# A change to a kernel

A Trainium2 kernel in raw Bass. Each change is traced through the code before it is run; then its result is given, and at the end why.

## The inputs

From the reference program:

~~~python
kernel_name = 'mk_gnn_preln_d2_gnn_r32_0f3869'
~~~

The reference program's inputs, by name, type and shape:

~~~text
x: float32 [3125, 64]
src: int32 [53125]
dst: int32 [53125]
edge_attr_16: float32 [53125, 16]
L0_gnn_W0: float32 [64, 64]
L0_gnn_b0: float32 [64]
L0_gnn_W1: float32 [64, 64]
L0_gnn_b1: float32 [64]
L0_gnn_W2: float32 [64, 64]
L0_gnn_b2: float32 [64]
L1_gnn_W_att1: float32 [144, 144]
L1_gnn_b_att1: float32 [144]
L1_gnn_W_att2: float32 [1, 144]
L1_gnn_b_att2: float32 [1]
L1_gnn_W_lin: float32 [64, 64]
L1_gnn_b_lin: float32 [64]
L1_gnn_W_ih: float32 [192, 64]
L1_gnn_b_ih: float32 [192]
L1_gnn_W_hh: float32 [192, 64]
L1_gnn_b_hh: float32 [192]
~~~

## The kernel

This version passes the check below. Parts that the changes do not touch are left out, as marked.

~~~python
import concourse.bass as bass
from concourse import mybir
from contextlib import ExitStack
F32 = mybir.dt.float32
BF16 = mybir.dt.bfloat16
F16 = mybir.dt.float16
I32 = mybir.dt.int32
ALU = mybir.AluOpType
ACT = mybir.ActivationFunctionType
AX = mybir.AxisListType
P = 128
N, D, ED, E = 3125, 64, 16, 53125
H1 = 2 * D + ED
# ... lines 14 to 18 left out
T = -(-E // P)
LAST_P = E // T
LAST_E = E - LAST_P * T
PAIR = 2 * P
NG = (E + NB * (PAIR - 1)) // PAIR
NG += NG % 4 and 4 - NG % 4
TT = 2 * NG
A_PART = (0, 0, 0, 1, 1, 1, 2, 2)
W_PART = (0, 1, 2, 0, 1, 2, 0, 1)
REC = 2 + len(A_PART) * ED // 2
TRASH = P * TT
WIN = 512
AC = NB * P
ACOLS = NB * AC + WIN
HW = H1 + 1
QL = HW + D
BIG = 2.0 ** 100
EPS = 1e-5
SPLIT3 = (0, 1, 2)
class Chain:
    def __init__(self, eng, sem, base=0):
        self.eng, self.sem, self.base, self.n = eng, sem, base, 0
    def link(self, ins):
        self.n += 1
        ins.then_inc(self.sem, 1)
        self.eng.wait_ge(self.sem, self.base + self.n)
    def step(self, idx, per):
# ... lines 46 to 53 stand in the diff
        step(i, i % unroll, lambda l, i=i: 0 <= i - l < count)
    if loops:
        with eng.Fori(0, loops) as r:
            for u in range(unroll):
                step(r * unroll + (head + u), u, lambda l: True)
    for i in range(head + loops * unroll, count + lag):
        step(i, i % unroll, lambda l, i=i: 0 <= i - l < count)
def node_parts():
    return (0, BN - BN % 16), (BN - BN % 16, BN)
def known(i):
    return isinstance(i, int)
def gnn_kernel(nc, x, src, dst, attr, w_gcn, b_gcn, w_att1t, b_att1, w_att2, b_att2, w_lint, b_lin,
               w_iht, b_ih, w_hht, b_hh, eye, upper, part_mask, out, dbg=None):
    dbg = dbg or {}
    table = nc.dram_tensor("edge_records", [TRASH + P, REC], F32, kind="Internal").ap()
    qtable = nc.dram_tensor("target_rows", [NB * P, QL], F32, kind="Internal").ap()
    with ExitStack() as ctx:
        def sb(name, shape, dt=F32):
            return ctx.enter_context(nc.sbuf_tensor(name, shape, dt))
        keep = dict(
            ident=sb("ident", [P, P]), identb=sb("identb", [P, P], BF16),
            upper=sb("upper_tri", [P, P]), ones=sb("ones", [P, P]), onesb=sb("onesb", [P, 1], BF16),
            iota=sb("iota_cols", [P, WIN], F16),
            x=sb("x_nodes", [P, NB, D]), h=sb("h_nodes", [P, NB, D]),
            bin_row=sb("bin_row", [1, NG + 8]),
            dinv=sb("dinv", [P, NB + 1]),
            wg=sb("w_gcn_sb", [D, 3, D]), bg=sb("b_gcn_sb", [P, 3, D]),
# ... lines 81 to 89 left out
def layernorm_relu(nc, v, ch, xin, hout, tmp, sq, st, eps_std_wait, sqrt_ready):
    ch.link(nc.vector.tensor_reduce(st[:, 0, :], xin, AX.X, ALU.add))
    ch.link(nc.vector.tensor_scalar(st[:, 0, :], st[:, 0, :], 1.0 / D, None, ALU.mult))
    ch.link(nc.vector.tensor_tensor(tmp, xin, st[:, 0, :].unsqueeze(2).to_broadcast([P, NB, D]), ALU.subtract))
    ch.link(nc.vector.tensor_tensor(sq, tmp, tmp, ALU.mult))
    ch.link(nc.vector.tensor_reduce(st[:, 1, :], sq, AX.X, ALU.add))
    nc.vector.tensor_scalar(st[:, 1, :], st[:, 1, :], 1.0 / D, EPS, ALU.mult, ALU.add).then_inc(sqrt_ready, 1)
    v.wait_ge(eps_std_wait, 1)
    ch.link(nc.vector.reciprocal(st[:, 3, :], st[:, 2, :]))
    ch.link(nc.vector.tensor_tensor(sq, tmp, st[:, 3, :].unsqueeze(2).to_broadcast([P, NB, D]), ALU.mult))
    ch.link(nc.vector.tensor_scalar(hout, sq, 0.0, None, ALU.max))
def rank_and_scatter(nc, ctx, keep, x, src, dst, attr, w_gcn, b_gcn, eye, upper, table, dbg):
    def sb(name, shape, dt=F32):
        return ctx.enter_context(nc.sbuf_tensor(name, shape, dt))
    def sem(name):
        return ctx.enter_context(nc.semaphore(name))
    UN = 16
    HALF = UN // 2
# ... lines 108 to 113 left out
    ring = sb("record_ring", [P, 2, HALF, REC])
    ring_i = sb("row_ring", [P, 2, HALF], I32)
    gate = sb("gate", [1, 2])
    with ExitStack() as c1:
# ... lines 118 to 128 left out
        hot = sb1("bin_hot", [P, NB, T])
# ... lines 130 to 138 left out
        pad = sb1("pad_records", [P, TT // 8, REC])
# ... lines 140 to 158 left out
        def edge_parts(dst_tile, dram, per):
# ... lines 160 to 164 left out
            rest = rest.unsqueeze(0)
            return [(dst_tile[0:main], full[0:main]), (dst_tile[main:LAST_P], full[main:LAST_P]),
                    (dst_tile[LAST_P:P, 0:LAST_E], rest)]
        with nc.Block() as block:
# ... lines 169 to 183 left out
            def _(act):
                act.dma_start(keep["ident"][:], eye).then_inc(loaded_const, 16)
# ... lines 186 to 193 left out
                nc.scalar.activation(keep["identb"][:], keep["ident"][:], ACT.Copy).then_inc(copied, 1)
# ... lines 195 to 198 left out
            def _(pool):
# ... lines 200 to 203 left out
                nc.gpsimd.iota(iota_b[:], [[1, NB]], base=0, channel_multiplier=0, allow_small_or_imprecise_dtypes=True)
                nc.gpsimd.iota(eidx[:], [[1, T]], base=0, channel_multiplier=T, allow_small_or_imprecise_dtypes=True)
                nc.gpsimd.iota(iota_g[:], [[1, NG]], base=0, channel_multiplier=0, allow_small_or_imprecise_dtypes=True)
                nc.gpsimd.iota(keep["iota"][:], [[1, WIN]], base=0, channel_multiplier=0,
# ... lines 208 to 218 left out
            def _(v):
# ... lines 220 to 226 left out
                nc.vector.tensor_scalar(int_a[:], src_i[:], float(DIV), None, ALU.mult)
                ch.link(nc.vector.tensor_scalar(int_b[:], dst_i[:], float(DIV), None, ALU.mult))
# ... lines 229 to 231 left out
                nc.vector.scalar_tensor_tensor(lo_f[:], f_a[:], float(-BN), src_i[:], ALU.mult, ALU.add)
                nc.vector.tensor_copy(dst_bin[:], int_b[:])
                nc.vector.scalar_tensor_tensor(dst_lo[:], int_b[:], float(-BN), dst_i[:], ALU.mult, ALU.add)
                nc.vector.scalar_tensor_tensor(dst_f[:], int_b[:], float(P - BN), dst_i[:], ALU.mult, ALU.add)
                v.wait_ge(pool_made, 1)
                ch.link(nc.vector.tensor_tensor(hot[:], f_a[:].unsqueeze(1).to_broadcast([P, NB, T]),
                                                iota_b[:].unsqueeze(2).to_broadcast([P, NB, T]), ALU.is_equal))
                hot2, cum2 = (a[:].rearrange("p b t -> p (b t)") for a in (hot, cum))
                ch.link(nc.vector.tensor_tensor_scan(cum2, hot2, hot2, 0.0, ALU.add, ALU.max))
                ch.link(nc.vector.tensor_copy(ends[:, 1:NB + 1], cum[:, :, T - 1]))
                nc.vector.tensor_tensor(cnt[:], ends[:, 1:NB + 1], ends[:, 0:NB], ALU.subtract).then_inc(counted, 1)
                v.wait_ge(prefixed, 1)
                ch.link(nc.vector.tensor_scalar(tot_i[:], ps_total[:], float(PAIR - 1), None, ALU.add))
                ch.link(nc.vector.tensor_scalar(tot_i[:], tot_i[:], 8, None, ALU.logical_shift_right))
                ch.link(nc.vector.tensor_copy(pairs[:], tot_i[:]))
                ch.link(nc.vector.tensor_tensor_scan(endp[:], pairs[:], pairs[:], 0.0, ALU.add, ALU.max))
                ch.link(nc.vector.tensor_tensor(off[:], endp[:], pairs[:], ALU.subtract))
                ch.link(nc.vector.tensor_scalar(off[:], off[:], float(PAIR), -1.0, ALU.mult, ALU.add))
                ch.link(nc.vector.tensor_tensor(off[:], off[:], ends[:, 0:NB], ALU.subtract))
                ch.link(nc.vector.tensor_tensor(off[:], off[:], ps_before[:], ALU.add))
                ch.link(nc.vector.tensor_tensor(cum[:], cum[:], off[:].unsqueeze(2).to_broadcast([P, NB, T]), ALU.add))
                ch.link(nc.vector.tensor_tensor(cum[:], cum[:], hot[:], ALU.mult))
                ch.link(nc.vector.tensor_reduce(f_a[:], cum[:].rearrange("p b t -> p t b"), AX.X, ALU.add))
# ... lines 255 to 259 left out
                ch.link(nc.vector.scalar_tensor_tensor(f_a[:], f_a[:], float(TT), f_b[:], ALU.mult, ALU.add))
                ch.link(nc.vector.tensor_scalar(f_b[:], eidx[:], float(E), None, ALU.is_ge))
                ch.link(nc.vector.scalar_tensor_tensor(f_b[:], eidx[:], float(TRASH - E), f_b[:], ALU.add, ALU.mult))
                ch.link(nc.vector.tensor_tensor(f_a[:], f_a[:], f_b[:], ALU.add))
                ch.link(nc.vector.tensor_copy(row_i[:], f_a[:]))
                c0 = cum[0:1, :, :].rearrange("p b t -> p (b t)")[:, 0:NG * NB].rearrange("p (g b) -> p g b", b=NB)
                ch.link(nc.vector.tensor_tensor(c0, iota_g[:].unsqueeze(2).to_broadcast([1, NG, NB]),
                                                endp[0:1, :].unsqueeze(1).to_broadcast([1, NG, NB]), ALU.is_ge))
                ch.link(nc.vector.tensor_reduce(f_b[0:1, 0:NG], c0, AX.X, ALU.add))
# ... lines 269 to 280 left out
    ps_deg = ctx.enter_context(nc.psum_tensor("ps_deg", [P, NB], F32))
    LOOPS = T // UN
    with nc.Block() as block:
        @block.vector
        def _(v):
            def half(i, k):
                t0 = i * UN + k * HALF
                if not known(i) or i >= 1:
                    v.wait_ge(scattered[k], i * (16 * HALF))
                ch = Chain(v, split, (i * 2 + k) * 3)
                bf = ring[:, k, :, 2:REC].bitcast(BF16).rearrange("p t (b c) -> p t b c", c=ED)
                a = attr_in[:, bass.ds(t0, HALF), :]
# ... lines 293 to 296 left out
                nc.vector.tensor_copy(ring_i[:, k, :], row_i[:, bass.ds(t0, HALF)])
                nc.vector.tensor_copy(ring[:, k, :, 0], dst_f[:, bass.ds(t0, HALF)])
                nc.vector.tensor_copy(ring[:, k, :, 1], lo_f[:, bass.ds(t0, HALF)])
                ch.link(nc.vector.tensor_copy(p0, a.unsqueeze(2).to_broadcast(s0)))
                ch.link(nc.vector.tensor_tensor(rest[:], a, p0[:, :, 0, :], ALU.subtract))
                ch.link(nc.vector.tensor_copy(p1, rest[:].unsqueeze(2).to_broadcast(s1)))
                nc.vector.tensor_tensor(p2, rest[:].unsqueeze(2).to_broadcast(s2), p1[:, :, 0:s2[2], :], ALU.subtract).then_inc(copied_ring, 1)
                if not known(i) or i >= 1:
                    v.wait_ge(lo_counted, i * 2 + k - 1)
                for t in range(HALF):
                    last = nc.vector.tensor_scalar(lo_hot[:, k, t, :], keep["iota"][:, 0:P], dst_lo[:, bass.ds(t0 + t, 1)], None, ALU.is_equal)
                last.then_inc(lo_hots, 1)
# ... lines 309 to 327 left out
        def _(pe):
            def half(i, k):
                pe.wait_ge(lo_hots, i * 2 + k + 1)
                for t in range(HALF):
                    first = known(i) and i + k + t == 0
                    last = nc.tensor.matmul(ps_deg[:], lo_hot[:, k, t, :], bin_hot[:, bass.ds(i * UN + k * HALF + t, 1), :],
                                            start=first, stop=False, skip_group_check=True)
                last.then_inc(lo_counted, 1)
# ... lines 336 to 341 left out
        def _(pool):
            def half(i, k):
# ... lines 344 to 346 left out
                nc.gpsimd.tensor_tensor(gate[:, 1:2], gate[:, 0:1], gate[:, 0:1], ALU.mult).then_inc(gated, 1)
# ... lines 348 to 368 left out
        self.eng, self.top = eng, top
# ... lines 370 to 374 left out
def adjacency_and_gcn(nc, ctx, keep, table, dbg):
    def sb(name, shape, dt=F32):
        return ctx.enter_context(nc.sbuf_tensor(name, shape, dt))
# ... lines 378 to 385 left out
    HG = NG // 2
    with ExitStack() as c1:
# ... lines 388 to 391 left out
        rec = adj[:, 0:2 * TT * REC].bitcast(F32).rearrange("p (t c) -> p t c", c=REC)
# ... lines 393 to 400 left out
        ps_t = c1.enter_context(nc.psum_tensor("ps_extremes", [P, 4, P], F32))
        ps_row = c1.enter_context(nc.psum_tensor("ps_rows", [1, 4, HG], F32))
# ... lines 403 to 409 left out
        with nc.Block() as block:
            @block.sync
            def _(sp):
                tv = table[0:TRASH, :].rearrange("(p t) c -> p t c", t=TT)
                for k in range(CH):
                    sp.dma_start(rec[:, k * TC:(k + 1) * TC, :], tv[:, k * TC:(k + 1) * TC, :]).then_inc(loaded[k], 16)
# ... lines 416 to 418 left out
            def _(pe):
                pe.wait_ge(to_pe, 1)
                for q in range(4):
                    last = nc.tensor.transpose(ps_t[0:HG, q, :], ext[:, q // 2, (q % 2) * HG:(q % 2 + 1) * HG], keep["ident"][:])
                last.then_inc(from_pe, 1)
                pe.wait_ge(to_pe, 2)
                for q in range(4):
                    last = nc.tensor.matmul(ps_row[0:1, q, :], mm[0:HG, q:q + 1], keep["ident"][0:HG, 0:HG], start=True, stop=True)
                last.then_inc(from_pe, 1)
# ... lines 428 to 430 left out
            def _(v):
# ... lines 432 to 443 left out
                nc.vector.tensor_reduce(ext[:, 1, :], dst_s[:], AX.X, ALU.max).then_inc(to_pe, 1)
                v.wait_ge(from_pe, 1)
                nc.vector.tensor_reduce(mm[0:HG, 0:2], ps_t[0:HG, 0:2, :], AX.X, ALU.min)
                nc.vector.tensor_reduce(mm[0:HG, 2:4], ps_t[0:HG, 2:4, :], AX.X, ALU.max).then_inc(to_pe, 1)
# ... lines 448 to 461 left out
    with ExitStack() as c2:
# ... lines 463 to 466 left out
        R = 2
# ... lines 468 to 471 left out
        ps = [c2.enter_context(nc.psum_tensor(f"ps_counts{k}", [P, WIN], F32)) for k in range(R)]
        cleared = sem2("adj_cleared")
        hots = sem2("hots_ready")
        counted = sem2("pair_counted")
        added = sem2("pair_added")
        far_hots, far_counted, far_added = sem2("far_hots"), sem2("far_counted"), sem2("far_added")
        vsteps = sem2("adj_vsteps")
        with nc.Block() as block:
# ... lines 480 to 484 left out
            def hot(v, g, u, target):
                for j in range(2):
                    nc.vector.tensor_scalar(src_hot[:, u, j, :], keep["iota"][:, 0:P], lo_s[:, bass.ds(g, 1), j], None, ALU.is_equal)
                    last = nc.vector.tensor_scalar(dst_hot[:, u, j, :], keep["iota"][:], target[:, bass.ds(g, 1), j], None, ALU.is_equal)
                return last
            def count(u):
                for j in range(2):
                    last = nc.tensor.matmul(ps[u][:], src_hot[:, u, j, :], dst_hot[:, u, j, :], start=(j == 0), stop=(j == 1))
                return last
            @block.vector
            def _(v):
# ... lines 496 to 498 left out
                step = AC + P
# ... lines 500 to 503 left out
                at = [None]
                def one(i, u, live):
                    if u == 0:
                        at[0] = load(win_i, i + LEAD - 1)
                    if live(0):
                        if not known(i) or i >= R:
                            v.wait_ge(counted, i - R + 1)
                        hot(v, i, u % R, rel_s).then_inc(hots, 1)
                    if live(1):
                        v.wait_ge(counted, i)
                        if not known(i) or i >= 2:
                            v.wait_ge(added, i - 1)
                        win = adj[:, bass.ds(at[0][u], WIN)]
                        nc.vector.tensor_tensor(win, win, ps[(u + 1) % R][:], ALU.add).then_inc(added, 1)
                run_steps(v, NG, 1, 4, one)
                v.wait_ge(added, NG)
            @block.tensor
            def _(pe):
                def one(i, u, live):
                    if live(0):
                        pe.wait_ge(hots, i + 1)
                        if not known(i) or i >= R:
                            pe.wait_ge(added, i - R + 1)
                        count(u % R).then_inc(counted, 1)
                run_steps(pe, NG, 0, 4, one)
        with nc.Block() as block:
            @block.vector
            def _(v):
                ch = Chain(v, vsteps, 3)
                wide = v.value_load(flag_i[0:1, 0:1], min_val=0, max_val=1)
                with v.If(wide != 0):
# ... lines 535 to 538 left out
                    with v.Fori(0, 7) as k:
                        with v.Fori(0, NG) as g:
                            v.load(load, bin_i[0:1, bass.ds(g + LEAD, 1)])
                            col = v.snap(load, min_val=0, max_val=(NB - 1) * AC)
                            hot(v, g, 0, far).then_inc(far_hots, 1)
                            v.wait_ge(far_counted, k * NG + g + 1)
                            win = adj[:, bass.ds(col + k * WIN, WIN)]
                            nc.vector.tensor_tensor(win, win, ps[0][:], ALU.add).then_inc(far_added, 1)
                            v.wait_ge(far_added, k * NG + g + 1)
                        nc.vector.tensor_scalar(far[:], far[:], float(-WIN), None, ALU.add).then_inc(far_hots, 1)
                        v.wait_ge(far_hots, (k + 1) * (NG + 1))
            @block.tensor
            def _(pe):
                wide = pe.value_load(flag_i[0:1, 0:1], min_val=0, max_val=1)
                with pe.If(wide != 0):
                    with pe.Fori(0, 7) as k:
                        with pe.Fori(0, NG) as g:
                            pe.wait_ge(far_hots, k * (NG + 1) + g + 1)
                            count(0).then_inc(far_counted, 1)
# ... lines 558 to 568 left out
    with nc.semaphore("split_vsteps") as vsteps, nc.Block() as block:
        @block.vector
        def _(v):
# ... lines 572 to 574 left out
            ch.link(nc.vector.tensor_tensor(h[:], h[:], h3[0][:, :, 0, :], ALU.subtract))
            ch.link(nc.vector.tensor_copy(h3[0][:, :, 1, :], h[:]))
            ch.link(nc.vector.tensor_tensor(h3[0][:, :, 2, :], h[:], h3[0][:, :, 1, :], ALU.subtract))
# ... lines 578 to 586 left out
def gcn_layer(nc, ctx, keep, adj, h3, h3_next, layer):
    def sb(name, shape, dt=F32):
        return ctx.enter_context(nc.sbuf_tensor(f"{name}_{layer}", shape, dt))
# ... lines 590 to 597 left out
    gathered, summed, turned, turned_c, multiplied, finished = (
        sem(x) for x in ("gathered", "summed", "turned", "turned_copied", "multiplied", "finished"))
    vsteps, zeroed = sem("layer_vsteps"), sem("agg_zeroed")
    last_layer = layer == 2
    with nc.Block() as block:
        @block.tensor
        def _(pe):
            def one(i, u, live):
                if live(0):
                    if not known(i) or i >= 2:
                        pe.wait_ge(summed, i - 1)
                    for k in range(NB):
                        last = nc.tensor.matmul(ps_agg[u][:], adj[:, bass.ds(i * P + k * AC, P)], h3[:, k, :, :],
                                                start=(k == 0), stop=(k == NB - 1))
                    last.then_inc(gathered, 1)
                if live(1):
                    pe.wait_ge(summed, i)
                    if not known(i) or i >= 3:
                        pe.wait_ge(turned_c, i - 2)
                    nc.tensor.transpose(ps_t[1 - u][:], agg[:, 1 - u, :], keep["ident"][:]).then_inc(turned, 1)
                if live(2):
                    pe.wait_ge(turned_c, i - 1)
                    if not known(i) or i >= 4:
                        pe.wait_ge(finished, i - 3)
                    nc.tensor.matmul(ps_o[u][:], agg_t[:, u, :], keep["wg"][:, layer, :], start=True, stop=True).then_inc(multiplied, 1)
            run_steps(pe, NB, 2, 2, one)
        @block.scalar
        def _(act):
            def one(i, u, live):
                if live(0):
                    act.wait_ge(turned, i + 1)
                    if not known(i) or i >= 2:
                        act.wait_ge(multiplied, i - 1)
                    nc.scalar.activation(agg_t[:, u, :], ps_t[u][0:D, :], ACT.Copy).then_inc(turned_c, 1)
            run_steps(act, NB, 0, 2, one)
        @block.vector
        def _(v):
# ... lines 635 to 637 left out
            def one(i, u, live):
                if live(0):
                    v.wait_ge(gathered, i + 1)
                    if not known(i) or i >= 2:
                        v.wait_ge(turned, i - 1)
                    nc.vector.tensor_reduce(agg[:, u, 0:D], ps_agg[u][:].rearrange("p s d -> p d s"), AX.X, ALU.add).then_inc(summed, 1)
                if live(2):
                    m = i - 2
                    dinv = keep["dinv"][:, bass.ds(m, 1)]
                    v.wait_ge(multiplied, i - 1)
                    ch.step(m, 2 if last_layer else 6)
                    r = res[:, u, :]
                    ch.link(nc.vector.scalar_tensor_tensor(r, ps_o[u][:], dinv, keep["bg"][:, layer, :], ALU.mult, ALU.add))
                    if last_layer:
                        xm = keep["x"][:, bass.ds(m, 1), :]
                        ch.link(nc.vector.tensor_tensor(xm, xm, res[:, u:u + 1, :], ALU.add))
                        nc.vector.memset(res[0:1, u, 0:1], 0.0).then_inc(finished, 1)
                    else:
                        part = [h3_next[:, bass.ds(m, 1), k, :] for k in range(3)]
                        r3 = res[:, u:u + 1, :]
                        ch.link(nc.vector.tensor_scalar(r, r, 0.0, dinv, ALU.max, ALU.mult))
                        ch.link(nc.vector.tensor_copy(part[0], r3))
                        ch.link(nc.vector.tensor_tensor(r3, r3, part[0], ALU.subtract))
                        ch.link(nc.vector.tensor_copy(part[1], r3))
                        ch.link(nc.vector.tensor_tensor(part[2], r3, part[1], ALU.subtract))
                        nc.vector.memset(res[0:1, u, 0:1], 0.0).then_inc(finished, 1)
                    ch.end()
            run_steps(v, NB, 2, 2, one)
class Bins:
    def __init__(self, eng, count):
        self.eng = eng
        self.regs = [eng.alloc_register(f"bin{k}") for k in range(count)]
    def __call__(self, row, at):
        self.eng.load(self.regs, row[0:1, bass.ds(at, len(self.regs))])
        return [self.eng.snap(r, min_val=0, max_val=NB - 1) for r in self.regs]
def attention(nc, ctx, keep, table, qtable, w_att1t, b_att1, w_att2, b_att2, w_lint, b_lin,
              w_iht, b_ih, w_hht, b_hh, part_mask, out, dbg):
    def sb(name, shape, dt=F32):
        return ctx.enter_context(nc.sbuf_tensor(name, shape, dt))
# ... lines 677 to 689 left out
def node_tables(nc, ctx, keep, p3, gi, w_edge, w2, w_hh, qtable, w_att1t, b_att1, w_att2, b_att2,
                w_lint, b_lin, w_iht, b_ih, w_hht, b_hh, part_mask):
    def sb(name, shape, dt=F32):
        return ctx.enter_context(nc.sbuf_tensor(name, shape, dt))
# ... lines 694 to 696 left out
    Q1, ONE, L1 = HW + 3 * D, 2 * H1 + 1 + 3 * D, 2 * HW + 3 * D
    w_node = sb("w_node", [D + 1, L1 + D])
    ql = sb("target_values", [P, NB, QL])
# ... lines 700 to 704 left out
    ps_t = [ctx.enter_context(nc.psum_tensor(f"ps_ht{k}", [P, P], F32)) for k in range(2)]
    ps_a = [ctx.enter_context(nc.psum_tensor(f"ps_source{k}", [P, HW], F32)) for k in range(2)]
    ps_q = [ctx.enter_context(nc.psum_tensor(f"ps_target{k}", [P, 3 * D + QL], F32)) for k in range(2)]
    weights, zeroed, normed, var_r, std_r, vsteps = (
        sem(x) for x in ("node_weights", "node_zeroed", "node_normed", "var_ready2", "std_ready2", "node_vsteps"))
    tiled, turned, turned_c, made, kept_a, kept_p, stored = (
        sem(x) for x in ("tiled", "h_turned_ready", "h_turned_copied", "made", "kept_act", "kept_parts", "stored"))
    loads = [(w_node[0:D, A1:A1 + H1], w_att1t[0:D, :]), (w_node[0:D, G1:G1 + 3 * D], w_iht),
             (w_node[0:D, Q1:Q1 + H1], w_att1t[D + ED:H1, :]), (w_node[0:D, L1:L1 + D], w_lint),
             (w_node[D:D + 1, A1:A1 + H1], b_att1.unsqueeze(0)),
             (w_node[D:D + 1, G1:G1 + 3 * D], b_ih.unsqueeze(0)),
             (w_node[D:D + 1, L1:L1 + D], b_lin.unsqueeze(0)),
             *((we[k * ED:(k + 1) * ED, 0:H1], w_att1t[D:D + ED, :]) for k in range(len(W_PART))),
             (mask[:], part_mask), (w2[:, 0:H1], w_att2[0, :].partition_broadcast(P)),
             (w2[:, H1:HW], b_att2.partition_broadcast(P)),
             (w_hh[0:D, :], w_hht), (w_hh[D:D + 1, :], b_hh.unsqueeze(0))]
    NW = len(loads)
    with nc.Block() as block:
# ... lines 723 to 735 left out
        def _(act):
# ... lines 737 to 740 left out
            def one(i, u, live):
                if live(0):
                    if not known(i) or i >= 2:
                        act.wait_ge(turned, i - 1)
                    nc.scalar.activation(tile[:, u:u + 1, 0:D], keep["h"][:, bass.ds(i, 1), :], ACT.Copy).then_inc(tiled, 1)
                if live(1):
                    act.wait_ge(turned, i)
                    if not known(i) or i >= 3:
                        act.wait_ge(made, i - 2)
                    nc.scalar.activation(h_t[0:D, 1 - u, :], ps_t[1 - u][0:D, :], ACT.Copy).then_inc(turned_c, 1)
                if live(2):
                    m = i - 2
                    act.wait_ge(made, i - 1)
                    nc.scalar.activation(gi[:, bass.ds(m, 1), :], ps_q[u][:, 0:3 * D].unsqueeze(1), ACT.Copy)
                    nc.scalar.activation(ql[:, bass.ds(m, 1), :], ps_q[u][:, 3 * D:].unsqueeze(1), ACT.Copy).then_inc(kept_a, 1)
            run_steps(act, NB, 2, 2, one)
        @block.tensor
        def _(pe):
            pe.wait_ge(weights, 16 * NW)
            pe.wait_ge(zeroed, 2)
            def one(i, u, live):
                if live(0):
                    pe.wait_ge(tiled, i + 1)
                    if not known(i) or i >= 2:
                        pe.wait_ge(turned_c, i - 1)
                    nc.tensor.transpose(ps_t[u][:], tile[:, u, :], keep["ident"][:]).then_inc(turned, 1)
                if live(1):
                    pe.wait_ge(turned_c, i)
                    if not known(i) or i >= 3:
# ... lines 770 to 774 left out
            run_steps(pe, NB, 1, 2, one)
        @block.vector
        def _(v):
            ch = Chain(v, vsteps)
            ch.link(nc.vector.memset(w_node[:], 0.0))
            nc.vector.memset(we[:, H1:HW], 0.0)
# ... lines 781 to 785 left out
            ch.link(nc.vector.tensor_copy(we_p[:, 0, :], we[:]))
            ch.link(nc.vector.tensor_tensor(we_r[:], we[:], we_p[:, 0, :], ALU.subtract))
            ch.link(nc.vector.tensor_copy(we_p[:, 1, :], we_r[:]))
            ch.link(nc.vector.tensor_tensor(we_p[:, 2, :], we_r[:], we_p[:, 1, :], ALU.subtract))
            ch.link(nc.vector.tensor_scalar(we[:], we_p[:, 0, :], mask[:, 0:1], None, ALU.mult))
            ch.link(nc.vector.scalar_tensor_tensor(we[:], we_p[:, 1, :], mask[:, 1:2], we[:], ALU.mult, ALU.add))
            ch.link(nc.vector.scalar_tensor_tensor(w_edge[:], we_p[:, 2, :], mask[:, 2:3], we[:], ALU.mult, ALU.add))
            before = ch.n
            ch.step(0, 3)
            def one(i, u, live):
                if live(0):
                    v.wait_ge(made, i + 1)
                    ch.base, ch.n = before + i * 3, 0
                    part = [p3[:, bass.ds(i, 1), k, :] for k in range(3)]
                    r = rest[:, u:u + 1, :]
                    ps = ps_a[u][:].unsqueeze(1)
                    ch.link(nc.vector.tensor_scalar(part[0], ps, 1.0, None, ALU.mult))
                    ch.link(nc.vector.tensor_tensor(r, ps, part[0], ALU.subtract))
                    ch.link(nc.vector.tensor_copy(part[1], r))
                    nc.vector.tensor_tensor(part[2], r, part[1], ALU.subtract).then_inc(kept_p, 1)
                    ch.end()
            run_steps(v, NB, 0, 2, one)
def edge_attention(nc, ctx, keep, p3, w_edge, w2, acc, table, qtable):
    def sb(name, shape, dt=F32):
        return ctx.enter_context(nc.sbuf_tensor(name, shape, dt))
    def sem(name):
# ... lines 812 to 842 stand in the diff
    ps_src = psum("ps_src", [P, 2, P])
    ps_top = psum("ps_top", [P, 2], n=1)[0]
    ps_sum = psum("ps_sum", [P, D + 1], n=1)[0]
# ... lines 846 to 855 stand in the diff
            eng.wait_ge(sem, i - back + 1)
    tview = table[0:TRASH, :].rearrange("(p t) c -> p t c", t=TT)
    with nc.Block() as block:
        @block.sync
# ... lines 860 to 886 stand in the diff
            bins = Bins(pe, U)
            at = [None]
            def one(i, u, live):
# ... lines 890 to 896 stand in the diff
                        nc.tensor.transpose(ps_turn[w % 2][:, j, :], hot[:, w, j, :], keep["identb"][:])
                    for j in range(2):
# ... lines 899 to 905 stand in the diff
                        for k in SPLIT3:
                            nc.tensor.matmul(ps_hid[w % 2][:, j, :], turn[:, w, j, :], p3[:, bass.ds(at[0][u], 1), k, :],
                                             start=(k == 0), stop=False)
# ... lines 909 to 924 stand in the diff
                                                    start=(k == 0), stop=(k == 1))
# ... lines 926 to 974 stand in the diff
            nc.vector.memset(top[:], -BIG)
            nc.vector.memset(acc[:], 0.0)
            nc.vector.memset(bin_i[:], 0).then_inc(setup, 1)
            v.wait_ge(setup, 1)
            nc.vector.tensor_copy(bin_i[0:1, AHEAD:AHEAD + NG], keep["bin_row"][0:1, 0:NG]).then_inc(setup, 1)
            v.wait_ge(setup, 2)
            v.sem_inc(ready, 1)
            bins = Bins(v, U + 5)
            at = [None]
# ... lines 984 to 1008 stand in the diff
                    done(v, hidden, i, 3)
                    v.wait_ge(gathered[w], (i - 3 - w) * (32 // U) + 32)
                    done(v, scored, i, 4)
# ... lines 1012 to 1059 stand in the diff
    def sem(name):
        return ctx.enter_context(nc.semaphore(name))
    msg, gh = sb("message", [P, NB, D]), sb("gates_msg", [P, NB, 3 * D])
    den, has = sb("den", [P, NB]), sb("has_edge", [P, NB])
    tile, m_t = sb("msg_tile", [P, 2, P]), sb("msg_turned", [D + 1, 2, P])
    rz, nn, t1 = sb("rz", [P, NB, 2 * D]), sb("nn", [P, NB, D]), sb("gru_t1", [P, NB, D])
    ps_t = [ctx.enter_context(nc.psum_tensor(f"ps_mt{k}", [P, P], F32)) for k in range(2)]
    ps_g = [ctx.enter_context(nc.psum_tensor(f"ps_gates{k}", [P, 3 * D], F32)) for k in range(2)]
    zeroed, begun, vsteps, tiled, turned, turned_c, made, kept, summed, gated, pre_n, n_done, stored = (
        sem(x) for x in ("gru_zeroed", "msg_ready", "gru_vsteps", "gru_tiled", "gru_turned", "gru_turned_c", "gru_made",
                         "gru_kept", "gru_summed", "gru_gated", "gru_pre_n", "gru_n", "out_stored"))
    x, h = keep["x"], keep["h"]
    with nc.Block() as block:
        @block.gpsimd
        def _(pool):
            nc.gpsimd.memset(tile[:], 0.0).then_inc(zeroed, 1)
        @block.scalar
        def _(act):
            act.wait_ge(begun, 1)
            act.wait_ge(zeroed, 2)
            def one(i, u, live):
                if live(0):
                    if not known(i) or i >= 2:
                        act.wait_ge(turned, i - 1)
                    nc.scalar.activation(tile[:, u:u + 1, 0:D], msg[:, bass.ds(i, 1), :], ACT.Copy).then_inc(tiled, 1)
                if live(1):
                    act.wait_ge(turned, i)
                    if not known(i) or i >= 3:
                        act.wait_ge(made, i - 2)
                    nc.scalar.activation(m_t[0:D, 1 - u, :], ps_t[1 - u][0:D, :], ACT.Copy).then_inc(turned_c, 1)
            run_steps(act, NB, 1, 2, one)
            act.wait_ge(summed, 1)
# ... lines 1092 to 1095 left out
        def _(pe):
            def one(i, u, live):
                if live(0):
                    pe.wait_ge(tiled, i + 1)
                    if not known(i) or i >= 2:
                        pe.wait_ge(turned_c, i - 1)
                    nc.tensor.transpose(ps_t[u][:], tile[:, u, :], keep["ident"][:]).then_inc(turned, 1)
                if live(1):
                    pe.wait_ge(turned_c, i)
                    if not known(i) or i >= 3:
                        pe.wait_ge(kept, i - 2)
                    nc.tensor.matmul(ps_g[1 - u][:], m_t[:, 1 - u, :], w_hh[:], start=True, stop=True).then_inc(made, 1)
            run_steps(pe, NB, 1, 2, one)
        @block.vector
        def _(v):
# ... lines 1111 to 1115 left out
            nc.vector.tensor_tensor(msg[:], acc[:, :, 1:D + 1], den[:].unsqueeze(2).to_broadcast([P, NB, D]), ALU.mult).then_inc(begun, 1)
            def one(i, u, live):
                if live(0):
                    v.wait_ge(made, i + 1)
                    nc.vector.tensor_scalar(gh[:, bass.ds(i, 1), :], ps_g[u][:].unsqueeze(1), 1.0, None, ALU.mult).then_inc(kept, 1)
            run_steps(v, NB, 0, 2, one)
            v.wait_ge(kept, NB)
            nc.vector.tensor_tensor(rz[:], gi[:, :, 0:2 * D], gh[:, :, 0:2 * D], ALU.add).then_inc(summed, 1)
            v.wait_ge(gated, 1)
            ch.link(nc.vector.tensor_tensor(t1[:], rz[:, :, 0:D], gh[:, :, 2 * D:3 * D], ALU.mult))
            nc.vector.tensor_tensor(nn[:], t1[:], gi[:, :, 2 * D:3 * D], ALU.add).then_inc(pre_n, 1)
            v.wait_ge(n_done, 1)
            z = rz[:, :, D:2 * D]
            ch.link(nc.vector.tensor_tensor(t1[:], msg[:], nn[:], ALU.subtract))
            ch.link(nc.vector.tensor_tensor(t1[:], t1[:], z, ALU.mult))
            ch.link(nc.vector.tensor_tensor(t1[:], t1[:], nn[:], ALU.add))
            ch.link(nc.vector.tensor_tensor(t1[:], t1[:], h[:], ALU.subtract))
            ch.link(nc.vector.tensor_tensor(t1[:], t1[:], has[:].unsqueeze(2).to_broadcast([P, NB, D]), ALU.mult))
            ch.link(nc.vector.tensor_tensor(t1[:], t1[:], h[:], ALU.add))
            ch.link(nc.vector.tensor_tensor(x[:], x[:], t1[:], ALU.add))
# ... lines 1136 to 1143 left out
_OUT = ((N, D), "float32")
def kernel(x, src, dst, edge_attr_16, L0_gnn_W0, L0_gnn_b0, L0_gnn_W1, L0_gnn_b1, L0_gnn_W2, L0_gnn_b2,
# ... lines 1146 to 1150 left out
    def turned(w):
        return np.ascontiguousarray(np.asarray(w).T)
    arrays = dict(
# ... lines 1154 to 1156 left out
        w_att1t=turned(L1_gnn_W_att1), b_att1=L1_gnn_b_att1, w_att2=L1_gnn_W_att2, b_att2=L1_gnn_b_att2,
        w_lint=turned(L1_gnn_W_lin), b_lin=L1_gnn_b_lin, w_iht=turned(L1_gnn_W_ih), b_ih=L1_gnn_b_ih,
        w_hht=turned(L1_gnn_W_hh), b_hh=L1_gnn_b_hh,
# ... lines 1160 to 1163 left out
    ins, args = {}, {}
    for name, a in arrays.items():
        a = np.ascontiguousarray(a)
        ins[f"in_{name}"] = a
        args[name] = nc.dram_tensor(f"in_{name}", a.shape, mybir.dt.from_np(a.dtype), kind="ExternalInput").ap()
    args["out"] = nc.dram_tensor("out_0", _OUT[0], F32, kind="ExternalOutput").ap()
    gnn_kernel(nc, **args)
    r = run_bass_kernel_spmd(nc, [ins], core_ids=[0])
    return r.results[0]["out_0"]
~~~

## The check

Each version is built for the chip and then run in the instruction-level simulator with its race detector on. The run must end, and the outputs must be finite and agree with the reference within bounds. A version can fail by a data race, a semaphore race, a deadlock, NaN or inf, wrong values, a read of memory that it has not written, or a refusal by the build. The simulator fills memory that was never written with NaN and refuses most reads of bytes that still belong to an earlier tile.

## Change 1, to the kernel above

~~~diff
--- before.py
+++ after.py
@@ -46,8 +46,9 @@
         self.base, self.n, self.per = idx * per, 0, per
     def end(self):
         assert self.n == self.per, (self.n, self.per)
-def run_steps(eng, count, lag, unroll, step):
-    head = -(-(2 * unroll + lag) // unroll) * unroll
+def run_steps(eng, count, lag, unroll, step, head=None):
+    if head is None:
+        head = -(-(2 * unroll + lag) // unroll) * unroll
     head = min(head, count - count % unroll)
     loops = (count - head) // unroll
     for i in range(head):
@@ -812,31 +813,30 @@
         return ctx.enter_context(nc.semaphore(name))
     def psum(name, shape, dt=F32, n=2):
         return [ctx.enter_context(nc.psum_tensor(f"{name}{k}", shape, dt)) for k in range(n)]
-    U = 8
+    U = 16
+    R = 8
     GR = 4
     AHEAD = 16
     bin_i = sb("bin_at2", [1, NG + 3 * AHEAD], I32)
-    rec = sb("rec_ring", [P, 2 * U, REC])
+    rec = sb("rec_ring", [P, 2 * R, REC])
     idx = sb("idx_ring", [P, 2 * U], I32)
     rows = sb("row_ring2", [P, 2 * U, QL])
     gate = sb("gate2", [1, 2])
-    hot = sb("hot", [P, 8, 2, P], BF16)
-    hot32 = sb("hot32", [P, 4, 2, P])
+    hot = sb("hot", [P, R, 2, P], BF16)
     neg = sb("neg", [P, 4, 2, P], BF16)
-    turn = sb("turn", [P, 8, 4, P], BF16)
+    turn = sb("turn", [P, R, 4, P], BF16)
     hid = sb("hidden_sum", [P, 2, HW])
     junk = sb("hidden_relu", [P, 2, 2, HW])
-    score = sb("score", [P, 8, 2])
-    by_src = sb("by_src", [P, 2, 2, P])
+    score = sb("score", [P, 4, 2])
+    by_src = sb("by_src", [P, R, 2, P])
     mx = sb("mx", [P, 4])
     mx2 = sb("mx2", [P, 4])
     parts = sb("top_parts", [P, 4, 2], BF16)
     new = sb("top_new", [P, 4])
     rise = sb("top_rise", [P, 4])
     scale = sb("scale", [P, 4])
-    arg = sb("arg", [P, 4, 2])
-    ew = sb("edge_weight", [P, 4, 2])
-    val = sb("weighted", [P, 2, 2, D + 1])
+    shift = sb("shift", [P, 4, 2])
+    weight = sb("edge_weight", [P, 4, 2, P])
     top = sb("top", [P, NB])
     ps_turn = psum("ps_turn", [P, 4, P], BF16)
     ps_hid = psum("ps_hid", [P, 2, HW])
@@ -846,10 +846,10 @@
     ready, setup, idx_ready, gated = (sem(x) for x in ("att_ready", "att_setup", "idx_ready", "gated2"))
     rec_in = [sem(f"rec_in{k}") for k in range(2)]
     gathered = [sem(f"gathered{k}") for k in range(U)]
-    (hots, turned, turned_c, negated, hidden, added, scored, laid, by_source, topped, top_back, floated, args,
-     weighed, valued, aggregated, summed) = (
+    (hots, turned, turned_c, negated, hidden, added, scored, laid, by_source, topped, top_back,
+     shifts, weighed, aggregated, summed) = (
         sem(x) for x in ("hots2", "turned2", "turned_c2", "negated", "hidden", "hid_added", "scored", "laid", "by_source",
-                         "topped", "top_back", "floated", "args", "weighed", "valued", "aggregated", "summed2"))
+                         "topped", "top_back", "shifts", "weighed", "aggregated", "summed2"))
     c_top = sem("c_top")
     def done(eng, sem, i, back):
         if not known(i) or i >= back:
@@ -860,27 +860,27 @@
         def _(sp):
             def one(i, u, live):
                 if u % GR == 0:
-                    h = u // GR
-                    if not known(i) or i >= U:
-                        sp.wait_ge(turned, i - U + GR)
-                        sp.wait_ge(hots, i - U + GR)
-                        sp.wait_ge(idx_ready, i - U + GR)
+                    h = u // GR % 2
+                    if not known(i) or i >= R:
+                        sp.wait_ge(turned, i - R + GR)
+                        sp.wait_ge(hots, i - R + GR)
+                        sp.wait_ge(idx_ready, i - R + GR)
                     sp.dma_start(rec[:, 2 * GR * h:2 * GR * (h + 1), :], tview[:, bass.ds(i * 2, 2 * GR), :]).then_inc(rec_in[h], 16)
-            run_steps(sp, NG, 0, U, one)
+            run_steps(sp, NG, 0, U, one, head=U)
             for h in range(2):
-                sp.wait_ge(rec_in[h], 16 * (NG // U))
+                sp.wait_ge(rec_in[h], 16 * (NG // R))
         @block.gpsimd
         def _(pool):
             pool.wait_ge(ready, 1)
             def one(i, u, live):
                 done(pool, gated, i, 1)
-                done(pool, valued, i, U)
+                done(pool, aggregated, i, U)
                 pool.wait_ge(idx_ready, i - u % GR + GR)
                 nc.gpsimd.tensor_tensor(gate[:, 1:2], gate[:, 0:1], gate[:, 0:1], ALU.mult).then_inc(gated, 1)
                 for t in (2 * u, 2 * u + 1):
                     pool.indirect_dma_start(rows[:, t, :], None, qtable[:, :],
                                             bass.IndirectOffsetOnAxis(ap=idx[:, t:t + 1], axis=0)).then_inc(gathered[u], 16)
-            run_steps(pool, NG, 0, U, one)
+            run_steps(pool, NG, 0, U, one, head=U)
         @block.tensor
         def _(pe):
             pe.wait_ge(ready, 1)
@@ -890,7 +890,7 @@
                 if u == 0:
                     at[0] = bins(bin_i, i + AHEAD - 2)
                 if live(1):
-                    w = (u - 1) % U
+                    w = (u - 1) % R
                     done(pe, hots, i, 1)
                     done(pe, turned_c, i, 3)
                     for j in range(2):
@@ -899,7 +899,7 @@
                         last = nc.tensor.transpose(ps_turn[w % 2][:, 2 + j, :], rec[:, 2 * w + j, 2:REC].bitcast(BF16), keep["identb"][:])
                     last.then_inc(turned, 1)
                 if live(2):
-                    w = (u - 2) % U
+                    w = (u - 2) % R
                     done(pe, turned_c, i, 2)
                     done(pe, added, i, 4)
                     for j in range(2):
@@ -909,16 +909,16 @@
                         last = nc.tensor.matmul(ps_hid[w % 2][:, j, :], turn[:, w, 2 + j, :], w_edge[:], start=False, stop=True)
                     last.then_inc(hidden, 1)
                 if live(4):
-                    w = (u - 4) % U
+                    w = (u - 4) % R
                     done(pe, laid, i, 4)
                     done(pe, topped, i, 6)
                     for j in range(2):
-                        last = nc.tensor.transpose(ps_src[w % 2][:, j, :], by_src[:, w % 2, j, :], keep["ident"][:])
+                        last = nc.tensor.transpose(ps_src[w % 2][:, j, :], by_src[:, w, j, :], keep["ident"][:])
                     last.then_inc(by_source, 1)
                 if live(6):
-                    w = (u - 6) % U
+                    w = (u - 6) % R
                     done(pe, topped, i, 6)
-                    done(pe, args, i, 7)
+                    done(pe, shifts, i, 7)
                     for j in range(2):
                         for k in range(2):
                             last = nc.tensor.matmul(ps_top[:, j:j + 1], turn[:, w, j, :], parts[:, w % 4, k:k + 1],
@@ -926,49 +926,46 @@
                     last.then_inc(top_back, 1)
                 if live(9):
                     w = (u - 9) % U
-                    done(pe, valued, i, 9)
-                    done(pe, floated, i, 9)
+                    done(pe, weighed, i, 9)
                     done(pe, summed, i, 10)
                     for j in range(2):
-                        last = nc.tensor.matmul(ps_sum[:], hot32[:, w % 4, j, :], val[:, w % 2, j, :],
+                        last = nc.tensor.matmul(ps_sum[:], weight[:, w % 4, j, :], rows[:, 2 * w + j, H1:QL],
                                                 start=(j == 0), stop=(j == 1))
                     last.then_inc(aggregated, 1)
-            run_steps(pe, NG, 9, U, one)
+            run_steps(pe, NG, 9, U, one, head=U)
         @block.scalar
         def _(act):
             act.wait_ge(ready, 1)
             def one(i, u, live):
+                if live(8):
+                    w = (u - 8) % R
+                    done(act, shifts, i, 8)
+                    done(act, summed, i, 12)
+                    done(act, aggregated, i, 12)
+                    for j in range(2):
+                        nc.scalar.activation(weight[:, w % 4, j, :], by_src[:, w, j, :], ACT.Exp, bias=shift[:, w % 4, j:j + 1])
+                    nc.scalar.activation(scale[:, w % 4:w % 4 + 1], rise[:, w % 4:w % 4 + 1], ACT.Exp, scale=-1.0).then_inc(weighed, 1)
                 if live(1):
-                    w = (u - 1) % U
-                    done(act, hots, i, 1)
-                    done(act, laid, i, 5)
-                    nc.scalar.activation(neg[:, w % 4, :, :], hot[:, w, :, :], ACT.Copy, bias=-BIG, scale=BIG).then_inc(negated, 1)
-                if live(6):
-                    w = (u - 6) % U
-                    done(act, aggregated, i, 10)
-                    nc.scalar.activation(hot32[:, w % 4, :, :], hot[:, w, :, :], ACT.Copy).then_inc(floated, 1)
-                if live(1):
-                    w = (u - 1) % U
+                    w = (u - 1) % R
                     done(act, turned, i, 1)
                     done(act, top_back, i, 9)
                     nc.scalar.activation(turn[:, w, :, :], ps_turn[w % 2][:], ACT.Copy).then_inc(turned_c, 1)
                 if live(3):
-                    w = (u - 3) % U
+                    w = (u - 3) % R
                     done(act, scored, i, 3)
                     done(act, negated, i, 3)
-                    done(act, by_source, i, 5)
+                    done(act, by_source, i, 11)
+                    done(act, weighed, i, 11)
                     for j in range(2):
-                        last = nc.scalar.activation(by_src[:, w % 2, j, :], neg[:, w % 4, j, :], ACT.Identity,
-                                                    bias=score[:, w, j:j + 1])
+                        last = nc.scalar.activation(by_src[:, w, j, :], neg[:, w % 4, j, :], ACT.Identity,
+                                                    bias=score[:, w % 4, j:j + 1])
                     last.then_inc(laid, 1)
-                if live(7):
-                    w = (u - 7) % U
-                    done(act, args, i, 7)
-                    done(act, summed, i, 11)
-                    done(act, valued, i, 11)
-                    nc.scalar.activation(scale[:, w % 4:w % 4 + 1], rise[:, w % 4:w % 4 + 1], ACT.Exp, scale=-1.0)
-                    nc.scalar.activation(ew[:, w % 4, :], arg[:, w % 4, :], ACT.Exp).then_inc(weighed, 1)
-            run_steps(act, NG, 7, U, one)
+                if live(1):
+                    w = (u - 1) % R
+                    done(act, hots, i, 1)
+                    done(act, laid, i, 5)
+                    nc.scalar.activation(neg[:, w % 4, :, :], hot[:, w, :, :], ACT.Copy, bias=-BIG, scale=BIG).then_inc(negated, 1)
+            run_steps(act, NG, 8, U, one, head=U)
         @block.vector
         def _(v):
             nc.vector.memset(gate[:], 1.0)
@@ -984,25 +981,23 @@
             def one(i, u, live):
                 if u == 0:
                     at[0] = bins(bin_i, i + AHEAD - 10)
-                w5, w7, w8, w10 = ((u - k) % U for k in (5, 7, 8, 10))
-                s5 = w5 % 4
-                if live(5):
-                    b5 = top[:, bass.ds(at[0][u + 5], 1)]
+                s5 = (u - 5) % 4
+                def top_at(back):
+                    return top[:, bass.ds(at[0][u + 10 - back], 1)]
                 def top_step(n):
                     v.wait_ge(c_top, (i - 5) * 6 + n)
                 if live(0):
                     if u % GR == 0:
-                        h = u // GR
-                        v.wait_ge(rec_in[h], (i - u) * (16 // U) + 16)
+                        h = u // GR % 2
+                        v.wait_ge(rec_in[h], (i - u) * (16 // R) + 16 * (u // R + 1))
                         if not known(i) or i >= U:
                             for k in range(GR):
-                                v.wait_ge(gathered[h * GR + k], (i - u) * (32 // U))
-                        nc.vector.tensor_copy(idx[:, 2 * GR * h:2 * GR * (h + 1)], rec[:, 2 * GR * h:2 * GR * (h + 1), 0]).then_inc(idx_ready, GR)
-                    done(v, turned, i, 8)
-                    done(v, floated, i, 8)
-                    done(v, negated, i, 8)
+                                v.wait_ge(gathered[u + k], (i - u) * (32 // U))
+                        nc.vector.tensor_copy(idx[:, 2 * u:2 * u + 2 * GR], rec[:, 2 * GR * h:2 * GR * (h + 1), 0]).then_inc(idx_ready, GR)
+                    done(v, turned, i, R)
+                    done(v, negated, i, R)
                     for j in range(2):
-                        last = nc.vector.tensor_scalar(hot[:, u, j, :], keep["iota"][:, 0:P], rec[:, 2 * u + j, 1:2], None, ALU.is_equal)
+                        last = nc.vector.tensor_scalar(hot[:, u % R, j, :], keep["iota"][:, 0:P], rec[:, 2 * (u % R) + j, 1:2], None, ALU.is_equal)
                     last.then_inc(hots, 1)
                 if live(3):
                     w = (u - 3) % U
@@ -1012,48 +1007,43 @@
                     nc.vector.tensor_tensor(hid[:], ps_hid[w % 2][:], rows[:, 2 * w:2 * w + 2, 0:HW], ALU.add).then_inc(added, 1)
                 if live(6):
                     done(v, topped, i, 6)
-                    nc.vector.tensor_scalar(top[:, bass.ds(at[0][u + 4], 1)], new[:, (s5 - 1) % 4:(s5 - 1) % 4 + 1], 1.0, None, ALU.mult).then_inc(c_top, 1)
+                    nc.vector.tensor_scalar(top_at(6), new[:, (s5 - 1) % 4:(s5 - 1) % 4 + 1], 1.0, None, ALU.mult).then_inc(c_top, 1)
                 if live(5):
                     done(v, by_source, i, 5)
-                    nc.vector.tensor_reduce(mx[:, s5:s5 + 1], ps_src[w5 % 2][:].rearrange("p j e -> p (j e)"), AX.X, ALU.max).then_inc(c_top, 1)
+                    nc.vector.tensor_reduce(mx[:, s5:s5 + 1], ps_src[(u - 5) % 2][:].rearrange("p j e -> p (j e)"), AX.X, ALU.max).then_inc(c_top, 1)
                 if live(3):
                     w = (u - 3) % U
                     done(v, added, i, 3)
+                    done(v, laid, i, 7)
                     for j in range(2):
                         last = nc.vector.scalar_tensor_tensor(junk[:, w % 2, j, :], hid[:, j, :], 0.0, w2[:], ALU.max, ALU.mult,
-                                                              accum_out=score[:, w, j:j + 1])
+                                                              accum_out=score[:, w % 4, j:j + 1])
                     last.then_inc(scored, 1)
                 if live(5):
                     top_step(1)
-                    nc.vector.tensor_tensor(mx2[:, s5:s5 + 1], mx[:, s5:s5 + 1], b5, ALU.max).then_inc(c_top, 1)
-                if live(7):
-                    done(v, top_back, i, 7)
-                    for j in range(2):
-                        last = nc.vector.tensor_scalar(arg[:, w7 % 4, j:j + 1], score[:, w7, j:j + 1], ps_top[:, j:j + 1], 64.0,
-                                                       ALU.subtract, ALU.min)
-                    last.then_inc(args, 1)
-                if live(5):
-                    top_step(2)
-                    nc.vector.tensor_copy(parts[:, s5, 0:1], mx2[:, s5:s5 + 1]).then_inc(c_top, 1)
-                if live(8):
-                    done(v, weighed, i, 8)
-                    done(v, aggregated, i, 10)
-                    nc.vector.tensor_tensor(val[:, w8 % 2, :, :], rows[:, 2 * w8:2 * w8 + 2, H1:QL],
-                                            ew[:, w8 % 4, :].unsqueeze(2).to_broadcast([P, 2, D + 1]), ALU.mult).then_inc(valued, 1)
-                if live(5):
-                    top_step(3)
-                    nc.vector.tensor_tensor(parts[:, s5, 1:2], mx2[:, s5:s5 + 1], parts[:, s5, 0:1], ALU.subtract).then_inc(c_top, 1)
+                    nc.vector.tensor_tensor(mx2[:, s5:s5 + 1], mx[:, s5:s5 + 1], top_at(5), ALU.max).then_inc(c_top, 1)
                 if live(10):
+                    w = (u - 10) % 4
                     done(v, aggregated, i, 10)
                     done(v, summed, i, 11)
                     a = acc[:, bass.ds(at[0][u], 1), :]
-                    nc.vector.scalar_tensor_tensor(a, a, scale[:, w10 % 4:w10 % 4 + 1], ps_sum[:].unsqueeze(1), ALU.mult, ALU.add).then_inc(summed, 1)
+                    nc.vector.scalar_tensor_tensor(a, a, scale[:, w:w + 1], ps_sum[:].unsqueeze(1), ALU.mult, ALU.add).then_inc(summed, 1)
+                if live(5):
+                    top_step(2)
+                    nc.vector.tensor_scalar(parts[:, s5, 0:1], mx2[:, s5:s5 + 1], -1.0, None, ALU.mult).then_inc(c_top, 1)
+                    top_step(3)
+                    nc.vector.scalar_tensor_tensor(parts[:, s5, 1:2], mx2[:, s5:s5 + 1], -1.0, parts[:, s5, 0:1], ALU.mult, ALU.subtract).then_inc(c_top, 1)
+                if live(7):
+                    w = (u - 7) % 4
+                    done(v, top_back, i, 7)
+                    done(v, weighed, i, 11)
+                    nc.vector.tensor_scalar(shift[:, w, :], ps_top[:], 1.0, None, ALU.mult).then_inc(shifts, 1)
                 if live(5):
                     top_step(4)
-                    nc.vector.tensor_tensor(new[:, s5:s5 + 1], parts[:, s5, 0:1], parts[:, s5, 1:2], ALU.add).then_inc(c_top, 1)
+                    nc.vector.scalar_tensor_tensor(new[:, s5:s5 + 1], parts[:, s5, 0:1], -1.0, parts[:, s5, 1:2], ALU.mult, ALU.subtract).then_inc(c_top, 1)
                     top_step(5)
-                    nc.vector.tensor_tensor(rise[:, s5:s5 + 1], new[:, s5:s5 + 1], b5, ALU.subtract).then_inc(topped, 1)
-            run_steps(v, NG, 10, U, one)
+                    nc.vector.tensor_tensor(rise[:, s5:s5 + 1], new[:, s5:s5 + 1], top_at(5), ALU.subtract).then_inc(topped, 1)
+            run_steps(v, NG, 10, U, one, head=U)
 def gru(nc, ctx, keep, gi, w_hh, acc, out):
     def sb(name, shape, dt=F32):
         return ctx.enter_context(nc.sbuf_tensor(name, shape, dt))
~~~

### Trace

1. The diff, hunk by hunk.
- `run_steps` gains `head`.
- Buffers: `U` 8 to 16, new `R = 8`. `rec` keeps 16 slots; `idx`, `rows` and `gathered` go to 16 groups. `hot32`, `arg`, `ew` and `val` go. `by_src` has 8 slots, `score` 4, new `shift` 4, `weight` [P,4,2,P] F32.
- Semaphores `floated`, `args` and `valued` go; `shifts` comes.
- sync and gpsimd: ring arithmetic in `R`; the gather waits on `aggregated`.
- tensor: `weight` times `rows` into `ps_sum`.
- scalar: stage 8 makes `weight` and `scale`; `neg` moves last.
- vector: negated `parts`, a `shift` copy, moved sum, `top_at`.

2. Does `head=U` break the loop? If NB is 25, the printed formula gives 59500//256 = 232 for NG. Then head = min(16, 224) = 16, loops = 216//16 = 13, and the tail starts at 224. In the Fori, i is at least 16, and the largest distance back is U = 16 in `done(pool, aggregated, i, U)`, giving i - 15, at least 1. Every guard dropped by `not known(i)` is valid there. Stages of at most 10 are all live.

3. Bins: vector loads U + 5 = 21 registers at i + 6. `top_at(5)` at u = 15 uses register 20, the last one. The tail load at i = 240 reads 246 to 266 of NG + 48 = 280 columns, and the memset covers the bytes beyond the copied row.

4. Record ring. At i = 8, u = 8, h = 0: sync waits `turned`, `hots` and `idx_ready` at 4, so groups 0 to 3 have left that half. Vector waits `(i - u) * 2 + 16 * (u // 8 + 1)`: 16 at i = 0, 32 at i = 8, 48 at i = 16. These match one DMA of 16 per half per eight groups. Each half has one DMA in flight, because the next issue needs `idx_ready`, which follows the previous wait. The final value 16 * 29 = 464 agrees.

5. Index and row rings. At i = 16 vector waits `gathered[u + k]` at 32, two gathers of 16, before rewriting `idx`. The hidden add waits `(i - 3 - w) * 2 + 32`, both gathers of that turn. Gather 16 overwrites row slot 0 after `aggregated` reaches 1, so the matmul reading slot 0 is finished, and its chain through `weighed`, `shifts` and vector's earlier add covers the other reader. That closes.

6. Arithmetic. `neg` is 0 or -2^100 and `by_src` is score plus `neg`. `parts` hold the negated top, so `ps_top` gives minus top per edge. Exp of `by_src + shift` gives the edge weight on its source column and exp of about -2^100, zero, elsewhere. A record whose one-hot is empty gets shift 0 and zero weights, so the old clamp to 64 is not needed. For an untouched node `parts` are 2^100 and 0, `new` is -2^100 and `rise` is 0. Values are finite and agree with the old formula.

7. Operand legality. `weight` and `rows` are both F32 and in SBUF, with output [P, 65] in one bank. `shift` as an activation bias is a [P,1] pointer operand. The `shift` copy has a single PSUM input. All are legal.

8. Four-slot `score`: group i - 3 overwrites group i - 7's, after `done(v, laid, i, 7)`, so it is guarded. `shift`: group i - 7 over i - 11, after `done(v, weighed, i, 11)`. `weight` and `scale`: group i - 8 over i - 12, after `aggregated` and `summed` at distance 12. `by_src`: group i - 3 over i - 11, after `by_source` and `weighed` at 11. Each has its own wait.

9. Four-slot `rise`: which wait protects its old contents? Vector in step i writes `rise[:, s5]` for group i - 5, over group i - 9. The reader is ScalarE's `nc.scalar.activation(scale[...], rise[...], ACT.Exp, scale=-1.0).then_inc(weighed, 1)`, now in its step g + 8. Group i - 9 is therefore read in scalar step i - 1. Vector needs `weighed` at i - 8 before this write. The removed block contained `done(v, weighed, i, 8)`, which gave exactly that. The new wait, `done(v, weighed, i, 11)`, gives only i - 10.

10. Can another wait carry it? Take the first reuse: group 4 over group 0, slot 0, vector step 9.
- `done(v, weighed, 9, 11)` emits nothing, and stage 10 is not live, so `aggregated` is not waited on either.
- `hidden` 7 (group 6) needs `turned_c` 7, done in scalar step 7.
- `by_source` 5 (group 4) needs `laid` 5, also scalar step 7.
- `laid` 3, `negated` 2, `turned` 2 and `top_back` 3 need nothing later on ScalarE.
- Record and gather waits lead to no `weighed` value.
Scalar's read for group 0 is in step 8, after `shifts` reaches 1 from vector step 7. Everything vector needs from ScalarE through step 9 ends inside scalar step 7. No path runs from the `rise` read to the write.

11. A middle trip, i = 100: vector writes `rise` of group 95 over group 91. It has waited `weighed` 90 and `aggregated` 91. The latter means PE finished group 90, having waited `weighed` 91, which is groups 0 to 90. Group 91's read increments `weighed` to 92. The order is one group short throughout, not only in the head. The Trainium skill's architecture page says engines run in parallel and synchronize only through semaphores, and that unsynced access to the same memory is a hazard.

12. Remaining stages, for a cycle. Scalar step i starts on `shifts` of group i - 8, made in vector step i - 1; that step needs `laid` and `turned_c` results from scalar step i - 3 at the latest. PE step i needs `weighed` of group i - 9, scalar step i - 1. PE needs `shifts` of group i - 7 in step i, and vector needs `top_back` of that group from PE step i - 1. No wait closes a circle. `parts` is safe: vector step i - 1 waited `top_back` for group i - 8 before step i writes.

13. SBUF grows mainly by `rows` and `by_src`, but the total cannot be formed from printed lines.

14. Weighing: rings, operands, arithmetic and progress hold. The one fault is the `rise` slot, where ScalarE's read of group i - 9 and vector's write of group i - 5 have no order, starting at vector step 9. The two may rarely meet in time, since vector is nearly two steps later, but a detector working from ordering should report it on the first reuse. The forecast is a data race.

Verdict before the run: it fails with a data race (chance of passing: 10 in 100).

### Result

The version failed with a data race.

~~~text
RaceCondition: Single-core race (core 0)
WRITE(top_rise) without proper synchronization with prior op READ(top_rise) which is Activation instruction #218, but this WRITE is only synchronized with Activation instructions through #214.
Prior Instruction I-7183 : ACT Activation out=[dt.float32@scale_set:[[4, 128], [1, 1]]] in=[dt.float32@top_rise_set:[[4, 128], [1, 1]], 0, -1, 0] func=ActivationFunctionType.Exp  update:S[weighed]++1
Current Instruction I-8103 : DVE TensorTensor wait:S[c_top]>=29 out=[dt.float32@top_rise_set:[[4, 128], [1, 1]]] in=[dt.float32@top_new_set:[[4, 128], [1, 1]], dt.float32@top_set:R[DVE_tmp_8092][[25, 128], [1, 1]]] op=AluOpType.subtract  update:S[topped]++1
~~~

## Trying a fix

Step 9 found this fault. Activation #218 is ScalarE's `rise` read that raises `weighed`; #214 is how far the write had synchronized. The TensorTensor waiting for `c_top` 29, (9 - 5) * 6 + 5, is vector step 9. The existing `weighed` wait needs distance 9.

~~~diff
--- before.py
+++ after.py
@@ -1037,5 +1037,5 @@
                     w = (u - 7) % 4
                     done(v, top_back, i, 7)
-                    done(v, weighed, i, 11)
+                    done(v, weighed, i, 9)
                     nc.vector.tensor_scalar(shift[:, w, :], ps_top[:], 1.0, None, ALU.mult).then_inc(shifts, 1)
                 if live(5):
~~~

At step 9 vector now waits for `weighed` 1, and in general for i - 8, before the `rise` write. This also covers `shift`, which needs only i - 10. The increment comes from scalar step i - 1, whose stage 8 needs `shifts` of vector step i - 2, so no circle forms. In the tail the wait stays below NG. The other reused slots were recounted and hold; left-out lines remain the risk, as do value bounds. Chance of passing: 88 in 100.

The patched version passed the check.

The pass confirms the order of ScalarE's `rise` read before vector's reuse; nothing was run on a chip. The patch cures the fault. It asks of the `shift` copy two groups more than its own slot needs. The same wait placed just before the `rise` write would leave the `shift` wait as it was. The recount of the other slots was not tested separately.

## Why change 1 failed

A ring slot may be rewritten only when the read of its old contents is ordered before the write. Between two engines a wait on a count that includes the reader's increment gives that order, and so does a chain of waits through other engines that leads from the read to the write. In the passing kernel `done(v, weighed, i, 8)`, in the removed `val` block ahead of the write, protected the slot; it waited for i - 7.

A chip is exposed too: the Trainium skill's architecture page says engines synchronize only through semaphores and calls unsynced access to the same memory a real hazard. A ScalarE delayed past the write would use a later group's `rise`, a wrong `scale` (not run).

The trace in hindsight. Steps 9 and 10 decided it, and the message confirms the missing order that they name; the patched version, which changes only the distance in the `weighed` wait, passed.

One detail in step 9 is false: the old wait "gave exactly that", namely `weighed` at i - 8. `done(v, weighed, i, 8)` waits for i - 7, groups up to i - 8, one more than needed.

Step 2 rested on NB = 25 from left-out lines; the message's 25-column stride on `top` supports it. Step 13's space total was left open; the failing version reached simulation, and the patched version, with the same buffers, passed.

To carry over. When a change removes a block or moves a reader to a later pipeline stage, recompute for every ring whose order may have rested on it whether the remaining waits, direct or chained, still cover the old slot's last read, including buffers the block itself did not touch.
